# A change to a kernel

A Trainium2 kernel in raw Bass. Each change is traced through the code before it is run; then its result is given, and at the end why.

## The inputs

The reference program's inputs, by name, type and shape:

~~~text
L0_attn_feat_patch: float32 [2, 2048, 256]
L0_attn_ln_w: float32 [256]
L0_attn_ln_b: float32 [256]
L0_attn_in_proj_W: float32 [96, 256]
L0_attn_conv_w: float32 [96, 1, 3]
L0_attn_conv_b: float32 [96]
L0_attn_x_proj_W: float32 [38, 96]
L0_attn_dt_proj_W: float32 [96, 6]
L0_attn_dt_proj_b: float32 [96]
L0_attn_A_log: float32 [96, 16]
L0_attn_D_param: float32 [96]
L0_attn_out_proj_W: float32 [256, 96]
L0_ffn_router_w: float32 [8, 256]
L0_ffn_gate_up_proj: float32 [8, 256, 1024]
L0_ffn_down_proj: float32 [8, 512, 256]
L0_ffn_shared_gate_w: float32 [256, 512]
L0_ffn_shared_up_w: float32 [256, 512]
L0_ffn_shared_down_w: float32 [512, 256]
L0_c: float32 [2, 256]
L0_wmod: float32 [256, 1536]
~~~

## The kernel

This version passes the check below. Parts that the changes do not touch are left out, as marked.

~~~python
import concourse.bass as bass
from concourse import mybir
from contextlib import ExitStack
F32 = mybir.dt.float32
BF16 = mybir.dt.bfloat16
I32 = mybir.dt.int32
ALU = mybir.AluOpType
ACT = mybir.ActivationFunctionType
AX = mybir.AxisListType
P = 128
B, L, D = 2, 2048, 256
DI, NS, RK = 96, 16, 6
E, FF = 8, 512
KD, KF = D // P, FF // P
CH = 512
NC = L // CH
TPC = CH // P
U = B * TPC
NT = B * L // P
D1A = P - DI
D1B = DI - D1A
NA, NB = NS, NS // 2
NTILE = NA + NB
RT = NT + E - 1
SR = 3 * B * NS
EW = KD * 2 * FF + KF * D
EPS = 1e-5
IN_T, IN_HI, GATE, UP, TANH, HID, HID_T, HID_HI, DOWN, RES = 0, 1, 2, 3, 3, 4, 5, 6, 7, 8
FIRST = 15
LAST_SLOTS = FIRST + 3 * (U - 1) + RES + 1
PROJ = {1 + 3 * k: k for k in range(U // 2)}
STATS = 12
CONV, SILU, SPLIT, ABS, LOG_IN, LOG, STEP, STEP_U = 0, 1, 4, 16, 17, 18, 19, 20
ITEM = {2 + 3 * k: k for k in range(5)}
ITEMS = 5
SPLIT_OPS = 7
PRO_SLOTS = STEP_U + 1
assert NTILE == 3 * U
EXPERTS_FROM, EXPERTS_EVERY = 5, 3
GS = 8
SA, CA, GA, SB, CB, GB = range(6)
class Chain:
    def __init__(self, eng, sem):
        self.eng, self.sem, self.off, self.n = eng, sem, 0, 0
        self.met = None
    def inc(self, ins):
        ins.then_inc(self.sem, 1)
        self.n += 1
        return self.n
    def wait(self, n=None):
        self.eng.wait_ge(self.sem, self.off + (self.n if n is None else n))
        if self.met is not None:
            self.eng.sem_inc(self.met, 1)
    def link(self, ins):
        self.inc(ins)
        self.wait()
    def loop(self, base, it, per):
        self.off, self.n = base + it * per, 0
    def end(self, base, per, times):
        assert self.n == per, ("steps of the loop", self.n, per)
        self.off, self.n = 0, base + per * times
def flat(ap):
    return ap.rearrange("p a n -> p (a n)")
def adaln_block(nc, x, lnw, lnb, inW, convw, convb, xW, dtW, dtb, alog, dpar, outW, rW, guW, dnW,
                sgW, suW, sdW, cond, wmod, consts, selc, out):
    ctx = ExitStack()
    with ctx:
        def sb(name, shape, dt=F32):
            return ctx.enter_context(nc.sbuf_tensor(name, shape, dt))
        def sem(name):
            return ctx.enter_context(nc.semaphore(name))
        xs = nc.dram_tensor("xs_sorted", [RT * P, D], F32, kind="Internal").ap()
        ys = nc.dram_tensor("ys_sorted", [RT * P, D], F32, kind="Internal").ap()
        R = sb("R", [P, NT, D])
        H = sb("H", [P, NT, D])
        WR = sb("WR", [P, E * EW])
# ... lines 77 to 80 left out
        MODB = sb("MODB", [P, B, 3, D])
        CST = sb("CST", [P, 2 * P + E * NT + RT])
# ... lines 83 to 93 left out
        st = sb("st", [P, U, 6])
        mv = sb("mv", [P, 2, U, 2])
        rs = sb("rs", [P, 2, U])
        nm = sb("nm", [P, 2, U])
        LG = sb("LG", [P, NT, E])
# ... lines 99 to 105 left out
        at = [0]
        def carve(*shape):
            n = 1
            for s in shape:
                n *= s
            ap = WR[:, at[0]:at[0] + n]
            at[0] += n
            if len(shape) == 1:
                return ap
            names = "abcd"[:len(shape)]
            return ap.rearrange(f"p ({' '.join(names)}) -> p {' '.join(names)}",
                                **{k: v for k, v in zip(names, shape)})
        XIN = carve(2, L + 2)
        MODA = carve(B, 3, D)
# ... lines 120 to 125 left out
        Apar = carve(NTILE)
        state = carve(NTILE)
        lnwc, lnbc = carve(KD), carve(KD)
        bia = carve(2)
        ysb = carve(2, CH)
        sel = carve(NTILE * P // 2).bitcast(BF16).rearrange("p (t c) -> p t c", t=NTILE)
        BsCs = carve(NC * CH).bitcast(BF16).rearrange("p (m a c) -> p m a c", m=NC, a=2)
        cv = carve(2, CH)
        bc = carve(2, CH)
# ... lines 135 to 146 left out
        STG = carve(EW)
        assert at[0] <= E * EW
        at[0] = base_dyn
        z = carve(U, D)
        zT = carve(B, KD, CH)
        assert at[0] <= E * EW
        HF = H[:, :, :].rearrange("p t d -> p (t d)")
        inR = HF[:, 0:3 * D].rearrange("p (k d) -> p k d", k=3)
        xR = HF[:, 768:768 + 6 * P].rearrange("p (m x d) -> p m x d", m=3, x=2)
        dtR = HF[:, 1536:1536 + 2 * B * RK].rearrange("p (x r) -> p x r", x=2)
        outR = HF[:, 1600:1600 + 3 * KD * P].rearrange("p (k m d) -> p k m d", k=KD, m=3)
        rR = HF[:, 2368:2368 + D]
        cT = HF[:, 2624:2624 + KD * B].rearrange("p (k b) -> p k b", k=KD)
        scT = HF[:, 2628:2628 + KD * B].rearrange("p (k b) -> p k b", k=KD)
        cB = HF[:, 2632:2632 + KD * B * P].rearrange("p (k b n) -> p k b n", k=KD, b=B)
        PS = ctx.enter_context(nc.psum_tensor("PS", [P, 8, CH], F32))
        names = ("z0 ex wl ab rt holda holdv holdp x sm wt wm cst ws wr xsz "
                 "d0 dch ach pch a0 t0 e0 w0 b0 m0 m1 "
                 "rv1 sq1 nm1 n1 h1 rv2 sq2 nm2 z1 zt zev xin xev "
                 "cv u dbc drr zz sp r1 dlt bs bb cb da cs sc g st y ye o x1 r0 "
                 "rv3 sq3 nm3 n3 h2 h3 ht htv gu sgs a atp atv y3 r3 lgc "
                 "oh rk pos s1 xr scd xt0 xt1 ht5 htv5 gu5 sg5 a5 at5 atv5 y5 yb5 ysd0 ysd1 fin od").split() + [f"gt{i}" for i in range(GS)] + "pi pv mx gg atl htl atl5 htl5 st00 st01 st10 st11 st20 st21 wh wlg wld wsh wsl spl rld".split()
        S = {n: sem("s_" + n) for n in names}
        WM = HF[:, NT * D - KD * 3 * D * 2:NT * D].rearrange("p (k n) -> p k n", k=KD)
        SELF = WR[:, base_dyn:base_dyn + NTILE * P]
        block = ctx.enter_context(nc.Block())
        def tok(c, u):
            if u < 0:
                c, u = c - 1, u + U
            return (u // TPC) * (NT // B) + c * TPC + u % TPC
        def batch(u):
            return u % U // TPC
        def Rt(c, u):
            return flat(R[:, bass.ds(tok(c, u), 1), :])
        def Ht(c, u):
            return flat(H[:, bass.ds(tok(c, u), 1), :])
        def uu(c, X):
            return XIN[:, X, bass.ds(c * CH, CH)]
        def dl(c, X):
            return flat(H[:, bass.ds(c * TPC + X * TPC // 2, TPC // 2), :])
        def ww(c, X):
            return flat(H[:, bass.ds(NT // B + c * TPC + X * TPC // 2, TPC // 2), :])
        SLOT = [R[:, b * NT // B:b * NT // B + 2 * TPC, :].rearrange("p t d -> p (t d)") for b in range(B)]
        spill = [nc.dram_tensor(f"spill{b}", [P, 2 * TPC * D], F32, kind="Internal").ap() for b in range(B)]
        LATE = (E - 2) * EW // 2
        STAGES = ((SLOT[0], SLOT[1]),
# ... lines 193 to 195 left out
        STAGE = [e % 3 for e in range(E - 2)] + [0, 0]
        def raw(e):
            return STAGES[STAGE[e]]
        def landed(e, part):
            return S[f"st{STAGE[e]}{part}"], 16 * STAGE[:e + 1].count(STAGE[e])
        def wgu(W, k, half):
            return W[:, k * 2 * FF + half * FF:k * 2 * FF + (half + 1) * FF]
        def wdn(W, k):
            return W[:, KD * 2 * FF + k * D:KD * 2 * FF + (k + 1) * D]
        SMALL = [0]
        def walk(slot, c, n, slots=NTILE):
            for j in range(slots):
                slot(c, n, j)
        def lead(pro_slot):
            for j in range(PRO_SLOTS):
                pro_slot(None, 0, j)
        def tile_at(f, j, after):
            u, r = divmod(j - FIRST - after, 3)
            if r != 0 or u >= U or not there(f, u):
                return None
            return u
        def reused(c, i):
            return not isinstance(c, int) or c >= 1 or i >= 2
        def scanned(c):
            return not isinstance(c, int) or c < NC
        def expert_at(c, j):
            e, r = divmod(j - EXPERTS_FROM, EXPERTS_EVERY)
            return e if isinstance(c, int) and c == NC and r == 0 and 0 <= e < E else None
        def proj_in(c, j):
            if scanned(c):
                return PROJ.get(j - 1)
            return j if j < U // 2 else None
        def proj_bank(c, k):
            return 5 if scanned(c) else k
        def there(f, u):
            return not isinstance(f, int) or 0 <= f * U + u < NT
        @block.sync
        def _(sp):
            def small(dst, src):
                sp.dma_start(dst, src).then_inc(S["sm"], 16)
                SMALL[0] += 16
            xv = x.rearrange("b (j p) d -> p b j d", p=P)
            for b in range(B):
                sp.dma_start(R[:, b * NT // B:(b + 1) * NT // B, :], xv[:, b]).then_inc(S["x"], 16)
            sp.dma_start(CST[:, :], consts).then_inc(S["cst"], 16)
            sp.dma_start(SELF[0:SR, :], selc).then_inc(S["cst"], 16)
            sp.dma_start(WM, wmod.rearrange("(k p) n -> p k n", p=P)).then_inc(S["wm"], 16)
# ... lines 243 to 274 left out
            def rows(x_, p0, p1, d0):
                n = p1 - p0
                small(par[p0:p1, x_, 0:3], convw[d0:d0 + n, 0, :])
                small(par[p0:p1, x_, 3:4], convb[d0:d0 + n].rearrange("(p a) -> p a", a=1))
                small(par[p0:p1, x_, 4:5], dtb[d0:d0 + n].rearrange("(p a) -> p a", a=1))
                if not (x_ == 1 and p0 > 0):
                    small(par[p0:p1, x_, 5:6], dpar[d0:d0 + n].rearrange("(p a) -> p a", a=1))
# ... lines 282 to 289 left out
            for t in range(RT):
                sp.dma_start(xs[t * P:(t + 1) * P, :], zero[:, :]).then_inc(S["xsz"], 16)
            sp.wait_ge(S["xev"], 2 * NC)
            for k in range(KD):
                sp.dma_start(wgu(STG, k, 0), sgW[k * P:(k + 1) * P, :]).then_inc(S["ws"], 16)
                sp.dma_start(wgu(STG, k, 1), suW[k * P:(k + 1) * P, :]).then_inc(S["ws"], 16)
            sp.dma_start(STG[:, KD * 2 * FF:EW].rearrange("p (k n) -> p k n", k=KF),
                         sdW.rearrange("(k p) n -> p k n", p=P)).then_inc(S["ws"], 16)
            sp.wait_ge(S["r3"], 2 * U)
            for b in range(B):
                sp.dma_start(spill[b], SLOT[b]).then_inc(S["spl"], 16)
            sp.wait_ge(S["spl"], 16 * B)
            sp.wait_ge(S["x1"], NT)
            sp.wait_ge(S["st"], NC * NTILE)
            for e in range(E):
                before = [d for d in range(e) if STAGE[d] == STAGE[e]]
# ... lines 306 to 318 left out
            def load(t, slot):
                sp.dma_start(tmp[:, slot, :], xs[bass.ds(t * P, P), :]).then_inc(S[f"xt{slot}"], 16)
            def store(t, slot):
                sp.wait_ge(S["yb5"], t + 1)
                sp.dma_start(ys[bass.ds(t * P, P), :], yb[:, slot, :]).then_inc(S[f"ysd{slot}"], 16)
            for t in range(5):
                if t >= 2:
# ... lines 326 to 334 left out
        @block.gpsimd
        def _(gp):
            ch = Chain(gp, S["pch"])
            gp.wait_ge(S["m1"], 1)
            ch.met = S["holdp"]
            b0 = ch.n
            with gp.Fori(0, NC) as c:
                ch.loop(b0, c, 2 * U)
                for u in range(U):
                    gp.wait_ge(S["h1"], c * U + u + 1)
                    gp.sem_inc(S["holdp"], 1)
                    ch.link(nc.gpsimd.tensor_tensor(tmp[:, u % 2, :], Ht(c, u),
# ... lines 347 to 350 left out
            def pro_slot(c, n, j):
                a, k = divmod(j - SPLIT, SPLIT_OPS)
                if a not in (0, 1):
                    return
                q, T_ = B * NS, nc.gpsimd
                if k >= 5 and c is not None:
                    gp.wait_ge(S["st"], c * NTILE + j + 1)
                    gp.sem_inc(S["holdp"], 1)
                src, dst = bc[0:SR, a, :], flat(BsCs[0:SR, bass.ds(n, 1), a, :])
                if k == 0:
                    gp.wait_ge(S["pv"], n * ITEMS + 1 + a)
                    gp.sem_inc(S["holdp"], 1)
                    ch.link(T_.tensor_copy(mid[0:SR, :], src))
                elif k == 1:
                    ch.link(T_.tensor_copy(dst, mid[0:SR, :]))
                elif k == 2:
                    ch.link(T_.tensor_tensor(spl[0:SR, 0, :], src, mid[0:SR, :], ALU.subtract))
                elif k == 3:
                    ch.link(T_.tensor_copy(mid[0:SR, :], spl[0:SR, 0, :]))
                elif k == 4:
                    ch.link(T_.tensor_tensor(spl[0:SR, 1, :], spl[0:SR, 0, :], mid[0:SR, :], ALU.subtract))
                elif k == 5:
                    ch.link(T_.tensor_copy(flat(BsCs[q:2 * q, bass.ds(n, 1), a, :]), mid[q:2 * q, :]))
                else:
                    T_.tensor_copy(flat(BsCs[2 * q:3 * q, bass.ds(n, 1), a, :]), spl[2 * q:3 * q, 1, :]) \
                        .then_inc(S["bs"], 1)
                    gp.wait_ge(S["bs"], n * 2 + a + 1)
                    gp.sem_inc(S["holdp"], 1)
            def scan_tile(c, i):
                gp.wait_ge(S["sc"], c * NTILE + i + 1)
                gp.wait_ge(S["cs"], c * NTILE + i + 1)
                if reused(c, i):
                    gp.wait_ge(S["y"], c * NTILE + i - 1)
                nc.gpsimd.tensor_tensor(g[:, i % 2, :], hs[:, i % 2, :], cs[:, i % 2, :], ALU.mult) \
                    .then_inc(S["g"], 1)
                nc.gpsimd.tensor_copy(state[:, i:i + 1], hs[:, i % 2, CH - 1:CH]).then_inc(S["st"], 1)
            def ffn_input(f, u):
                q = f * U
                gp.wait_ge(S["n3"], q + u + 1)
                gp.sem_inc(S["holdp"], 1)
# ... lines 391 to 393 left out
                    gp.sem_inc(S["holdp"], 1)
# ... lines 395 to 397 left out
                gp.sem_inc(S["holdp"], 1)
# ... lines 399 to 424 left out
            gp.wait_ge(S["pos"], 1)
            gp.wait_ge(S["xsz"], 16 * RT)
            for t in range(NT):
                gp.wait_ge(S["xr"], t + 1)
# ... lines 429 to 439 left out
        def _(act):
            act.wait_ge(S["wm"], 16 * 5)
            nc.scalar.activation(scT[:, :, :], cT[:, :, :], ACT.Silu).then_inc(S["a0"], 1)
            act.wait_ge(S["sm"], SMALL[0])
            nc.scalar.activation(Apar[:, :], Apar[:, :], ACT.Exp).then_inc(S["a0"], 1)
            def root(c, which, rvs, sqs):
                act.wait_ge(S[rvs], c + 1)
                nc.scalar.activation(rs[:, which, :], rs[:, which, :], ACT.Sqrt).then_inc(S[sqs], 1)
            def normed(c, nms):
                act.wait_ge(S[nms], c + 1)
                act.sem_inc(S["holda"], 1)
            with act.Fori(0, NC) as c:
                root(c, 0, "rv1", "sq1")
                normed(c, "nm1")
                for u in range(U):
                    nc.scalar.activation(Ht(c, u), Rt(c, u), ACT.Identity, bias=nm[:, 0, u:u + 1],
                                         scale=rs[:, 0, u:u + 1]).then_inc(S["n1"], 1)
                root(c, 1, "rv2", "sq2")
                normed(c, "nm2")
                for u in range(U):
                    nc.scalar.activation(z[:, u, :], Ht(c, u), ACT.Identity, bias=nm[:, 1, u:u + 1],
                                         scale=rs[:, 1, u:u + 1]).then_inc(S["z1"], 1)
                for b in range(B):
                    act.wait_ge(S["zt"], c * U + (b + 1) * TPC)
                    nc.scalar.activation(flat(zT[:, b, :, :]), flat(PS[:, KD * b:KD * b + KD, :]), ACT.Copy) \
                        .then_inc(S["zev"], 1)
                act.wait_ge(S["xin"], c + 1)
                act.sem_inc(S["holda"], 1)
                for X in range(2):
                    nc.scalar.activation(XIN[:, X, bass.ds(c * CH + 1, CH)], PS[:, 4 + X, :], ACT.Identity,
                                         bias=bia[:, X:X + 1]).then_inc(S["xev"], 1)
            def pro_slot(c, n, j):
                if j == SILU:
                    for X in range(2):
                        act.wait_ge(S["cv"], n * 2 + X + 1)
                        act.sem_inc(S["holda"], 1)
                        nc.scalar.activation(uu(n, X), cv[:, X, :], ACT.Silu, bias=par[:, X, 3:4]).then_inc(S["u"], 1)
                if (k := ITEM.get(j - 1)) is not None:
                    act.wait_ge(S["pi"], n * ITEMS + k + 1)
                    if k < 2:
                        nc.scalar.activation(bc[0:SR, k, :], PS[0:SR, 5, :], ACT.Copy).then_inc(S["pv"], 1)
                    elif k == 2:
                        nc.scalar.activation(dr[0:B * RK, :], PS[0:B * RK, 5, :], ACT.Copy).then_inc(S["pv"], 1)
                    else:
                        nc.scalar.activation(vz[:, k - 3, :], PS[:, 5, :], ACT.Identity, bias=par[:, k - 3, 4:5]) \
                            .then_inc(S["pv"], 1)
                if j == ABS:
                    act.wait_ge(S["pv"], n * ITEMS + ITEMS)
                    for X in range(2):
                        nc.scalar.activation(et[:, X, :], vz[:, X, :], ACT.Abs).then_inc(S["ab"], 1)
                    for X in range(2):
                        act.wait_ge(S["ab"], n * 2 + X + 1)
                        nc.scalar.activation(et[:, X, :], et[:, X, :], ACT.Exp, scale=-1.0).then_inc(S["ex"], 1)
                if j == LOG:
                    for X in range(2):
                        act.wait_ge(S["wl"], n * 2 + X + 1)
                        nc.scalar.activation(cv[:, X, :], cv[:, X, :], ACT.Ln).then_inc(S["sp"], 1)
            def scan_tile(c, i):
                X = int(i >= NA)
# ... lines 499 to 502 left out
                act.sem_inc(S["holda"], 1)
# ... lines 504 to 509 left out
            def rows_in(f, u):
                nc.scalar.activation(Ht(f, u), Rt(f, u), ACT.Identity, bias=nm[:, 0, u % U:u % U + 1],
                                     scale=rs[:, 0, u % U:u % U + 1]).then_inc(S["n3"], 1)
            def ffn_slot(f, j):
                q = f * U
# ... lines 515 to 529 left out
                if (u := tile_at(f, j, IN_T - 4)) is not None and not 0 <= u < 2:
                    rows_in(f, u)
            def high_parts(hi, src, n, half):
                nc.scalar.activation(hi, src, ACT.Copy, scale=0.5 if half else 1.0).then_inc(S[n], 1)
            def split_expert(e):
                if e >= E - 2:
                    act.wait_ge(S["wlg"], E - 2)
                    act.wait_ge(S["wld"], E - 2)
                for m, (lo, n) in enumerate(((0, KD * 2 * FF), (KD * 2 * FF, KF * D))):
                    act.wait_ge(*landed(e, m))
                    high_parts(WRh[:, e * EW + lo:e * EW + lo + n], raw(e)[m][:, 0:n], "wh", m == 1)
            def slot(c, n, j):
                if scanned(c):
                    scan_tile(c, j)
                if n is not None:
                    pro_slot(c, n, j)
                ffn_slot(c - 1, j)
                if (e := expert_at(c, j)) is not None:
                    split_expert(e)
            lead(pro_slot)
            act.wait_ge(S["ws"], 16 * (2 * KD + 1))
            high_parts(WSh[:, 0:KD * 2 * FF], STG[:, 0:KD * 2 * FF], "wsh", False)
            high_parts(WSh[:, KD * 2 * FF:EW], STG[:, KD * 2 * FF:EW], "wsh", True)
# ... lines 553 to 559 left out
            act.wait_ge(S["s1"], 1)
            nc.scalar.activation(S1[:, :], S1[:, :], ACT.Sigmoid).then_inc(S["a0"], 1)
            act.wait_ge(S["a0"], 3)
            act.wait_ge(S["h3"], NT)
            for t in range(NT):
                nc.scalar.activation(H[:, t, :], H[:, t, :], ACT.Copy, scale=S1[:, t:t + 1]).then_inc(S["xr"], 1)
            def step5(s, par_):
                if not isinstance(s, int) or s < RT:
                    act.wait_ge(S["ht5"], s + 1)
                    nc.scalar.activation(flat(hT[:, par_, 0, :, :]), PS[:, 2, 0:D], ACT.Copy).then_inc(S["htv5"], 1)
                if not isinstance(s, int) or 1 <= s <= RT:
                    act.wait_ge(S["gu5"], s)
                    nc.scalar.activation(sg[:, 1 - par_, :], PS[:, 4 * (1 - par_), :], ACT.Tanh, scale=0.5) \
                        .then_inc(S["sg5"], 1)
                if not isinstance(s, int) or 2 <= s <= RT + 1:
                    act.wait_ge(S["at5"], s - 1)
                    nc.scalar.activation(flat(aT[:, par_, 0, :, :]), PS[:, 6, :], ACT.Copy).then_inc(S["atv5"], 1)
# ... lines 577 to 589 left out
        def _(v):
            V = nc.vector
            ch = Chain(v, S["dch"])
            ch.link(V.memset(HF[:, 0:2624], 0.0))
            ch.link(V.memset(XIN[:, :, :], 0.0))
            ch.inc(V.memset(state[:, :], 0.0))
            ch.inc(V.memset(one[:, :], 1.0))
            ch.link(V.memset(par[:, :, :], 0.0))
            V.memset(zero[:, :], 0.0).then_inc(S["z0"], 1)
            v.wait_ge(S["cst"], 32)
            ch.link(V.tensor_copy(sel[0:SR, :, :].rearrange("p t c -> p (t c)"), SELF[0:SR, :]))
            v.wait_ge(S["a0"], 1)
            V.tensor_copy(cB[:, :, :, :], scT[:, :, :].unsqueeze(3).to_broadcast([P, KD, B, P])).then_inc(S["b0"], 1)
            v.wait_ge(S["t0"], 1)
            for m in range(3):
                for k in range(KD):
                    ch.inc(V.tensor_copy(winT[:, m, k, :], PS[:, m // 2, ((m % 2) * KD + k) * P:((m % 2) * KD + k + 1) * P]))
# ... lines 607 to 614 left out
            for k in range(KD):
                ch.inc(V.tensor_copy(wrT[:, k, :], PS[:, 5, (2 + k) * P:(2 + k) * P + E]))
            ch.wait()
            ch.link(V.tensor_copy(wrp[:, 0, :, :], wrT[:, :, :]))
            ch.link(V.tensor_tensor(wrp[:, 1, :, :], wrT[:, :, :], wrp[:, 0, :, :], ALU.subtract))
# ... lines 620 to 622 left out
            for m in range(3):
                for k in range(KD):
                    ch.inc(V.tensor_scalar(winT[:, m, k, :], winT[:, m, k, :], lnwc[:, k:k + 1], None, ALU.mult))
            v.wait_ge(S["m0"], 1)
            for b in range(B):
                for j in range(3):
                    for hf in range(2):
                        m = 2 * j + hf
                        dst = (MODA if m < 3 else MODB)[:, b, m % 3, :]
                        src = PS[:, 3 * b + j, hf * D:(hf + 1) * D]
                        if m in (CA, CB):
                            ch.inc(V.tensor_scalar(dst, src, 1.0, None, ALU.add))
                        else:
                            ch.inc(V.tensor_copy(dst, src))
            ch.wait()
            for gate in (MODA[:, :, GA, :], MODB[:, :, GB - 3, :]):
                sgn = tmp[:, :, :]
                mag = yb[:, :, :]
                ch.inc(V.tensor_scalar(sgn, gate, 0.0, None, ALU.is_ge))
# ... lines 642 to 645 left out
                ch.link(V.tensor_tensor(gate, sgn, mag, ALU.mult))
            v.wait_ge(S["a0"], 2)
            ch.link(V.tensor_scalar(Apar[:, :], Apar[:, :], -0.001, None, ALU.mult))
            v.sem_inc(S["m1"], 1)
            def stats(src, which, c, rvs):
                n0 = ch.n
                for u in range(U):
                    ch.inc(V.bn_stats(st[:, u, :], src(c, u)))
                for u in range(U):
                    ch.wait(n0 + u + 1)
                    ch.inc(V.bn_aggr(mv[:, which, u, :], st[:, u, :]))
                ch.wait()
                ch.link(V.tensor_scalar(rs[:, which, :], mv[:, which, :, 1], EPS, None, ALU.add))
                V.reciprocal(rs[:, which, :], rs[:, which, :]).then_inc(S[rvs], 1)
            def mean_term(which, c, sqs, nms):
                v.wait_ge(S[sqs], c + 1)
                V.scalar_tensor_tensor(nm[:, which, :], mv[:, which, :, 0], -1.0, rs[:, which, :], ALU.mult, ALU.mult) \
                    .then_inc(S[nms], 1)
            v.wait_ge(S["x"], 16 * B)
            ch.met = S["holdv"]
            b0, per = ch.n, 4 * U + 2 + U
            with v.Fori(0, NC) as c:
                ch.loop(b0, c, per)
                stats(Rt, 0, c, "rv1")
                mean_term(0, c, "sq1", "nm1")
                n0 = ch.n
                for u in range(U):
                    v.wait_ge(S["n1"], c * U + u + 1)
                    ch.inc(V.tensor_tensor(Ht(c, u), Ht(c, u), MODA[:, u // TPC, CA, :], ALU.mult))
                for u in range(U):
                    ch.wait(n0 + u + 1)
                    V.tensor_tensor(Ht(c, u), Ht(c, u), MODA[:, u // TPC, SA, :], ALU.add).then_inc(S["h1"], 1)
                v.wait_ge(S["h1"], c * U + U)
                v.sem_inc(S["holdv"], 1)
                stats(Ht, 1, c, "rv2")
                mean_term(1, c, "sq2", "nm2")
            ch.end(b0, per, NC)
            ch.met = None
            v.wait_ge(S["xev"], 2 * NC)
            v.wait_ge(S["r0"], 1)
            def pro_slot(c, n, j):
                if j in (CONV, CONV + 1):
                    X = j - CONV
                    ch.link(V.tensor_scalar(cv[:, X, :], XIN[:, X, bass.ds(n * CH, CH)], par[:, X, 0:1], None, ALU.mult))
                    ch.link(V.scalar_tensor_tensor(cv[:, X, :], XIN[:, X, bass.ds(n * CH + 1, CH)], par[:, X, 1:2],
                                                   cv[:, X, :], ALU.mult, ALU.add))
                    V.scalar_tensor_tensor(cv[:, X, :], XIN[:, X, bass.ds(n * CH + 2, CH)], par[:, X, 2:3],
                                           cv[:, X, :], ALU.mult, ALU.add).then_inc(S["cv"], 1)
                if j == ABS:
                    v.wait_ge(S["pv"], n * ITEMS + ITEMS)
                    for X in range(2):
                        V.tensor_scalar(dl(n, X), vz[:, X, :], 0.0, None, ALU.max).then_inc(S["mx"], 1)
                if j == LOG_IN:
                    for X in range(2):
                        v.wait_ge(S["ex"], n * 2 + X + 1)
                        ch.link(V.tensor_scalar(cv[:, X, :], et[:, X, :], 1.0, None, ALU.add))
                        V.scalar_tensor_tensor(et[:, X, :], cv[:, X, :], -1.0, et[:, X, :], ALU.add, ALU.subtract) \
                            .then_inc(S["wl"], 1)
                if j == STEP:
                    for X in range(2):
                        v.wait_ge(S["mx"], n * 2 + X + 1)
                        v.wait_ge(S["sp"], n * 2 + X + 1)
                        ch.link(V.tensor_tensor(dl(n, X), dl(n, X), cv[:, X, :], ALU.add))
                        V.tensor_tensor(dl(n, X), dl(n, X), et[:, X, :], ALU.subtract).then_inc(S["dlt"], 1)
                if j == STEP_U:
                    for X in range(2):
                        v.wait_ge(S["dlt"], n * 2 + X + 1)
                        v.wait_ge(S["u"], n * 2 + X + 1)
                        ch.inc(V.scalar_tensor_tensor(ww(n, X), dl(n, X), 0.001, uu(n, X), ALU.mult, ALU.mult))
                    ch.wait()
            def y_out(c, X):
                v.wait_ge(S["y"], c * NTILE + (NA if X == 0 else NTILE))
                V.scalar_tensor_tensor(ysb[:, X, :], uu(c, X), par[:, X, 5:6], PS[:, 3, :],
                                       ALU.mult, ALU.add).then_inc(S["ye"], 1)
            def scan_tile(c, i):
                X = int(i >= NA)
                v.wait_ge(S["bb"], c * NTILE + i + 1)
                ch.link(V.tensor_tensor(PS[:, i % 2, :], ww(c, X), PS[:, i % 2, :], ALU.mult))
                v.wait_ge(S["da"], c * NTILE + i + 1)
                if reused(c, i):
                    v.wait_ge(S["g"], c * NTILE + i - 1)
                    v.wait_ge(S["st"], c * NTILE + i - 1)
                V.tensor_tensor_scan(hs[:, i % 2, :], dA[:, i % 2, :], PS[:, i % 2, :], state[:, i:i + 1],
                                     ALU.mult, ALU.add).then_inc(S["sc"], 1)
                if i == NA:
                    y_out(c, 0)
            def proj_slot(c, f, j):
                if j == 0:
                    y_out(f, 1)
                if (k := proj_in(c, j)) is not None:
                    bank = proj_bank(c, k)
                    v.wait_ge(S["o"], f * U + 2 * k + 2)
                    for u in (2 * k, 2 * k + 1):
                        ch.link(V.tensor_tensor(yb[:, u % 2, :], PS[:, bank, (u % 2) * D:(u % 2 + 1) * D],
                                                MODA[:, u // TPC, GA, :], ALU.mult))
                        V.tensor_tensor(Rt(f, u), Rt(f, u), yb[:, u % 2, :], ALU.add).then_inc(S["x1"], 1)
                if j == STATS:
                    v.wait_ge(S["x1"], f * U + U)
# ... lines 744 to 746 left out
                    v.sem_inc(S["holdv"], 1)
# ... lines 748 to 773 left out
            def low_parts(lo, hi, src, n, half):
                V.scalar_tensor_tensor(lo, src, 0.5 if half else 1.0, hi, ALU.mult, ALU.subtract).then_inc(S[n], 1)
            def split_expert(e):
                v.wait_ge(S["wh"], 2 * e + 2)
                if e >= E - 2:
                    v.wait_ge(S["wlg"], E - 2)
                lo, hi = e * EW + KD * 2 * FF, (e + 1) * EW
                low_parts(WRl[:, lo:hi], WRh[:, lo:hi], raw(e)[1][:, 0:KF * D], "wld", True)
            def slot(c, n, j):
                if scanned(c):
                    scan_tile(c, j)
                if n is not None:
                    pro_slot(c, n, j)
                if there(c - 1, 0):
                    proj_slot(c, c - 1, j)
                ffn_slot(c - 1, j)
                if (e := expert_at(c, j)) is not None:
                    split_expert(e)
# ... lines 792 to 833 left out
            for e in range(E):
                ch.inc(V.tensor_tensor_scan(inc_[:, e, :], ones_row, cum[:, e, :], 0.0, ALU.mult, ALU.add))
            ch.wait()
            cmp_ = scr[:, NT * E:2 * NT * E].rearrange("p (e t) -> p e t", e=E)
            nti = yb[:, 0, 64:64 + E]
# ... lines 839 to 859 left out
            def step5(s, par_):
# ... lines 861 to 873 left out
                if not isinstance(s, int) or s >= 3:
                    q = 1 - par_
                    v.wait_ge(S["y5"], s - 2)
                    if not isinstance(s, int) or s >= 5:
                        v.wait_ge(S[f"ysd{q}"], (s - 3) // 2 * 16 if isinstance(s, int) else ysw[0])
                    V.tensor_copy(yb[:, q, :], PS[:, 3, 0:D]).then_inc(S["yb5"], 1)
            ysw = [None]
# ... lines 881 to 893 left out
            for t in range(NT):
                v.wait_ge(S[f"gt{t % GS}"], 16 * (t // GS + 1))
                ch.link(V.tensor_tensor(H[:, t, :], H[:, t, :], MODB[:, t // (NT // B), GB - 3, :], ALU.mult))
                V.tensor_tensor(R[:, t, :], R[:, t, :], H[:, t, :], ALU.add).then_inc(S["fin"], 1)
        @block.tensor
        def _(pe):
            T = nc.tensor
            pe.wait_ge(S["cst"], 32)
            pe.wait_ge(S["sm"], SMALL[0])
            pe.wait_ge(S["z0"], 1)
            for m in range(3):
                for k in range(KD):
# ... lines 906 to 917 left out
            for k in range(KD):
                last = T.transpose(PS[:, 5, (2 + k) * P:(2 + k) * P + E], rR[0:E, k * P:(k + 1) * P], ident[0:E, 0:E])
            last.then_inc(S["t0"], 1)
            pe.wait_ge(S["e0"], 1)
            for X, ms in ((0, (0, 1)), (1, (2,))):
                j, n = 0, len(ms) * KD
                for m in ms:
                    for k in range(KD):
                        last = T.matmul(PS[:, 7, X:X + 1], winT[:, m, k, :], lnbc[:, k:k + 1],
                                        start=(j == 0), stop=(j == n - 1))
                        j += 1
            last.then_inc(S["w0"], 1)
            pe.wait_ge(S["b0"], 1)
            for b in range(B):
                for j in range(3):
                    for k in range(KD):
                        last = T.matmul(PS[:, 3 * b + j, :], cB[:, k, b, :], WM[:, k, j * CH:(j + 1) * CH],
                                        start=(k == 0), stop=(k == KD - 1))
            last.then_inc(S["m0"], 1)
            pe.wait_ge(S["m1"], 1)
            with pe.Fori(0, NC) as c:
                for u in range(U):
                    b, i = u // TPC, u % TPC
                    pe.wait_ge(S["z1"], c * U + u + 1)
                    for k in range(KD):
                        last = T.transpose(PS[:, KD * b + k, i * P:(i + 1) * P], z[:, u, k * P:(k + 1) * P], ident)
                    last.then_inc(S["zt"], 1)
                pe.wait_ge(S["zev"], c * B + B)
                for X, ops in ((0, ((0, 0), (1, 1))), (1, ((2, 1),))):
                    j, n = 0, len(ops) * KD
                    for m, b in ops:
                        for k in range(KD):
                            last = T.matmul(PS[:, 4 + X, :], winT[:, m, k, :], zT[:, b, k, :],
                                            start=(j == 0), stop=(j == n - 1))
                            j += 1
                last.then_inc(S["xin"], 1)
            def pro_slot(c, n, j):
                if (k := ITEM.get(j)) is None:
                    return
                if not isinstance(n, int) or n * ITEMS + k >= 1:
                    pe.wait_ge(S["pv"], n * ITEMS + k)
                if c is not None:
                    if (u := tile_at(c - 1, j - 1, HID)) is not None:
                        pe.wait_ge(S["a"], (c - 1) * U + u + 1)
                    if there(c - 1, 0) and j - 1 in PROJ:
                        pe.wait_ge(S["x1"], (c - 1) * U + 2 * PROJ[j - 1] + 2)
                if k < 3:
                    w, r = ((wxBT, SR), (wxCT, SR), (wxDT, B * RK))[k]
                    if k == 0:
                        pe.wait_ge(S["u"], n * 2 + 2)
                    for X in range(2):
                        last = T.matmul(PS[0:r, 5, :], w[:, X, :], uu(n, X), start=(X == 0), stop=(X == 1))
                else:
                    last = T.matmul(PS[:, 5, :], wdtT[0:B * RK, k - 3, :], dr[0:B * RK, :], start=True, stop=True)
                last.then_inc(S["pi"], 1)
            def bcast_B(c, i):
                if reused(c, i):
                    pe.wait_ge(S["sc"], c * NTILE + i - 1)
                T.matmul(PS[:, i % 2, :], sel[0:SR, i, :], flat(BsCs[0:SR, bass.ds(c, 1), 0, :]), start=True, stop=True) \
                    .then_inc(S["bb"], 1)
            def bcast_C(c, i):
                if not isinstance(c, int) or c + i >= 1:
                    pe.wait_ge(S["cs"], c * NTILE + i)
                T.matmul(PS[:, 2, :], sel[0:SR, i, :], flat(BsCs[0:SR, bass.ds(c, 1), 1, :]), start=True, stop=True) \
                    .then_inc(S["cb"], 1)
            def sum_states(c, i):
                pe.wait_ge(S["g"], c * NTILE + i + 1)
                if i == 0 and there(c - 1, 0):
                    pe.wait_ge(S["ye"], c * 2)
                if i == NA:
                    pe.wait_ge(S["ye"], c * 2 + 1)
                T.matmul(PS[:, 3, :], ident, g[:, i % 2, :],
                         start=(i in (0, NA)), stop=(i in (NA - 1, NTILE - 1))).then_inc(S["y"], 1)
# ... lines 991 to 1016 left out
            def proj_slot(c, f, n, j):
                if (k := PROJ.get(j)) is not None:
                    if k == 0:
                        if n is not None:
                            pe.wait_ge(S["pv"], n * ITEMS)
                    elif n is not None:
                        pe.wait_ge(S["pv"], n * ITEMS + k)
                    else:
                        pe.wait_ge(S["x1"], f * U + 2 * k)
                    if (u := tile_at(f, j, HID)) is not None:
                        pe.wait_ge(S["a"], f * U + u + 1)
                    proj_pair(c, f, k)
            def transposes(bank, src, sname):
                for k in range(KD):
                    last = T.transpose(PS[:, bank, k * P:(k + 1) * P], src[:, k * P:(k + 1) * P], ident)
                last.then_inc(S[sname], 1)
            def product(o, n, lhs, wh, wl):
                for k in range(n):
                    T.matmul(o, lhs[:, 0, k, :], wh(k), start=(k == 0), stop=False)
                    T.matmul(o, lhs[:, 0, k, :], wl(k), start=False, stop=False)
                    last = T.matmul(o, lhs[:, 1, k, :], wh(k), start=False, stop=(k == n - 1))
                return last
            def a_transposes(p, sname):
                for k in range(KF):
                    last = T.transpose(PS[:, 6, k * P:(k + 1) * P], av[:, p, k * P:(k + 1) * P], ident)
                last.then_inc(S[sname], 1)
            def router(p):
                for m in range(KD * 4):
                    last = T.matmul(PS[:, 7, 0:E], hT[:, p, m // 2 % 2, m // 4, :], wrp[:, m % 2, m // 4, :],
                                    start=(m == 0), stop=(m == KD * 4 - 1))
                last.then_inc(S["rt"], 1)
# ... lines 1048 to 1089 left out
            def slot(c, n, j):
                if scanned(c):
                    scan_tile(c, n, j)
                if j == 0 and there(c - 1, 0):
                    sum_states(c - 1, NTILE - 1)
                if not scanned(c) and j < U // 2:
                    proj_pair(c, c - 1, j)
                ffn_slot(c, c - 1, n, j)
                if scanned(c) and there(c - 1, 0):
                    proj_slot(c, c - 1, n, j)
                if n is not None:
                    pro_slot(c, n, j)
# ... lines 1102 to 1120 left out
            def part(W, e, lo, n):
                return W[:, bass.ds(e * EW + lo, n)]
# ... lines 1123 to 1158 left out
_INS = ["L0_attn_feat_patch", "L0_attn_ln_w", "L0_attn_ln_b", "L0_attn_in_proj_W", "L0_attn_conv_w", "L0_attn_conv_b",
# ... lines 1160 to 1162 left out
def _consts():
# ... lines 1164 to 1166 left out
    jrow = np.broadcast_to(np.tile(np.arange(NT, dtype=np.float32) * P, E), (P, E * NT))
    jtile = np.broadcast_to(np.arange(RT, dtype=np.float32), (P, RT))
    cst = np.concatenate([ident, ltri, jrow, jtile], 1)
# ... lines 1170 to 1177 left out
def kernel(**inputs):
    import numpy as np
    import concourse.bacc as bacc
    from concourse.bass_utils import run_bass_kernel_spmd
    nc = bacc.Bacc("TRN2", target_bir_lowering=False, num_devices=1)
    arrays = {f"in_{n}": np.ascontiguousarray(inputs[n]) for n in _INS}
    arrays["in_consts"], arrays["in_sel"] = _consts()
    args = [nc.dram_tensor(n, a.shape, mybir.dt.from_np(a.dtype), kind="ExternalInput").ap() for n, a in arrays.items()]
    o = nc.dram_tensor("out_0", (B, L, D), F32, kind="ExternalOutput").ap()
    adaln_block(nc, *args, o)
    r = run_bass_kernel_spmd(nc, [arrays], core_ids=[0])
    return r.results[0]["out_0"]
~~~

## The check

Each version is built for the chip and then run in the instruction-level simulator with its race detector on. The run must end, and the outputs must be finite and agree with the reference within bounds. A version can fail by a data race, a semaphore race, a deadlock, NaN or inf, wrong values, a read of memory that it has not written, or a refusal by the build. The simulator fills memory that was never written with NaN and refuses most reads of bytes that still belong to an earlier tile.

## Change 1, to the kernel above

~~~diff
--- before.py
+++ after.py
@@ -128,6 +128,10 @@
         lnwc, lnbc = carve(KD), carve(KD)
         bia = carve(2)
         ysb = carve(2, CH)
+        stx = carve(NT, 6)
+        mvx = carve(NT, 2)
+        rsx = carve(NT)
+        nmx = carve(NT)
         sel = carve(NTILE * P // 2).bitcast(BF16).rearrange("p (t c) -> p t c", t=NTILE)
         BsCs = carve(NC * CH).bitcast(BF16).rearrange("p (m a c) -> p m a c", m=NC, a=2)
         cv = carve(2, CH)
@@ -149,25 +153,25 @@
         at[0] = base_dyn
         z = carve(U, D)
         zT = carve(B, KD, CH)
+        cT, scT = carve(KD, B), carve(KD, B)
+        cB = carve(KD, B, P)
         assert at[0] <= E * EW
-        HF = H[:, :, :].rearrange("p t d -> p (t d)")
+        HF = H[:, TPC:NT // B, :].rearrange("p t d -> p (t d)")
         inR = HF[:, 0:3 * D].rearrange("p (k d) -> p k d", k=3)
         xR = HF[:, 768:768 + 6 * P].rearrange("p (m x d) -> p m x d", m=3, x=2)
         dtR = HF[:, 1536:1536 + 2 * B * RK].rearrange("p (x r) -> p x r", x=2)
         outR = HF[:, 1600:1600 + 3 * KD * P].rearrange("p (k m d) -> p k m d", k=KD, m=3)
         rR = HF[:, 2368:2368 + D]
-        cT = HF[:, 2624:2624 + KD * B].rearrange("p (k b) -> p k b", k=KD)
-        scT = HF[:, 2628:2628 + KD * B].rearrange("p (k b) -> p k b", k=KD)
-        cB = HF[:, 2632:2632 + KD * B * P].rearrange("p (k b n) -> p k b n", k=KD, b=B)
+        ROWS_END = 2368 + D
         PS = ctx.enter_context(nc.psum_tensor("PS", [P, 8, CH], F32))
-        names = ("z0 ex wl ab rt holda holdv holdp x sm wt wm cst ws wr xsz "
+        names = ("z0 mev gates ex wl ab rt holda holdv holdp x sm wt wm cst ws wr xsz "
                  "d0 dch ach pch a0 t0 e0 w0 b0 m0 m1 "
                  "rv1 sq1 nm1 n1 h1 rv2 sq2 nm2 z1 zt zev xin xev "
                  "cv u dbc drr zz sp r1 dlt bs bb cb da cs sc g st y ye o x1 r0 "
                  "rv3 sq3 nm3 n3 h2 h3 ht htv gu sgs a atp atv y3 r3 lgc "
                  "oh rk pos s1 xr scd xt0 xt1 ht5 htv5 gu5 sg5 a5 at5 atv5 y5 yb5 ysd0 ysd1 fin od").split() + [f"gt{i}" for i in range(GS)] + "pi pv mx gg atl htl atl5 htl5 st00 st01 st10 st11 st20 st21 wh wlg wld wsh wsl spl rld".split()
         S = {n: sem("s_" + n) for n in names}
-        WM = HF[:, NT * D - KD * 3 * D * 2:NT * D].rearrange("p (k n) -> p k n", k=KD)
+        WM = H[:, NT - KD * 3 * 2:NT, :].rearrange("p (k t) d -> p k (t d)", k=KD)
         SELF = WR[:, base_dyn:base_dyn + NTILE * P]
         block = ctx.enter_context(nc.Block())
         def tok(c, u):
@@ -335,7 +339,7 @@
         @block.gpsimd
         def _(gp):
             ch = Chain(gp, S["pch"])
-            gp.wait_ge(S["m1"], 1)
+            gp.wait_ge(S["gates"], 1)
             ch.met = S["holdp"]
             b0 = ch.n
             with gp.Fori(0, NC) as c:
@@ -440,25 +444,25 @@
         def _(act):
             act.wait_ge(S["wm"], 16 * 5)
             nc.scalar.activation(scT[:, :, :], cT[:, :, :], ACT.Silu).then_inc(S["a0"], 1)
-            act.wait_ge(S["sm"], SMALL[0])
-            nc.scalar.activation(Apar[:, :], Apar[:, :], ACT.Exp).then_inc(S["a0"], 1)
             def root(c, which, rvs, sqs):
                 act.wait_ge(S[rvs], c + 1)
                 nc.scalar.activation(rs[:, which, :], rs[:, which, :], ACT.Sqrt).then_inc(S[sqs], 1)
             def normed(c, nms):
                 act.wait_ge(S[nms], c + 1)
                 act.sem_inc(S["holda"], 1)
-            with act.Fori(0, NC) as c:
-                root(c, 0, "rv1", "sq1")
-                normed(c, "nm1")
+            def normalise_x(c):
+                act.wait_ge(S["nm1"], c * 2 + 2)
+                act.sem_inc(S["holda"], 1)
                 for u in range(U):
                     nc.scalar.activation(Ht(c, u), Rt(c, u), ACT.Identity, bias=nm[:, 0, u:u + 1],
                                          scale=rs[:, 0, u:u + 1]).then_inc(S["n1"], 1)
+            def normalise_h(c):
                 root(c, 1, "rv2", "sq2")
                 normed(c, "nm2")
                 for u in range(U):
                     nc.scalar.activation(z[:, u, :], Ht(c, u), ACT.Identity, bias=nm[:, 1, u:u + 1],
                                          scale=rs[:, 1, u:u + 1]).then_inc(S["z1"], 1)
+            def inputs_out(c):
                 for b in range(B):
                     act.wait_ge(S["zt"], c * U + (b + 1) * TPC)
                     nc.scalar.activation(flat(zT[:, b, :, :]), flat(PS[:, KD * b:KD * b + KD, :]), ACT.Copy) \
@@ -468,6 +472,20 @@
                 for X in range(2):
                     nc.scalar.activation(XIN[:, X, bass.ds(c * CH + 1, CH)], PS[:, 4 + X, :], ACT.Identity,
                                          bias=bia[:, X:X + 1]).then_inc(S["xev"], 1)
+            act.wait_ge(S["rv1"], 1)
+            nc.scalar.activation(rsx[:, :], rsx[:, :], ACT.Sqrt).then_inc(S["sq1"], 1)
+            normalise_x(0)
+            act.wait_ge(S["sm"], SMALL[0])
+            nc.scalar.activation(Apar[:, :], Apar[:, :], ACT.Exp).then_inc(S["a0"], 1)
+            act.wait_ge(S["m0"], 1)
+            act.wait_ge(S["t0"], 1)
+            act.wait_ge(S["m1"], 1)
+            with act.Fori(0, NC - 1) as c:
+                normalise_x(c + 1)
+                normalise_h(c)
+                inputs_out(c)
+            normalise_h(NC - 1)
+            inputs_out(NC - 1)
             def pro_slot(c, n, j):
                 if j == SILU:
                     for X in range(2):
@@ -590,7 +608,7 @@
         def _(v):
             V = nc.vector
             ch = Chain(v, S["dch"])
-            ch.link(V.memset(HF[:, 0:2624], 0.0))
+            ch.link(V.memset(HF[:, 0:ROWS_END], 0.0))
             ch.link(V.memset(XIN[:, :, :], 0.0))
             ch.inc(V.memset(state[:, :], 0.0))
             ch.inc(V.memset(one[:, :], 1.0))
@@ -598,8 +616,66 @@
             V.memset(zero[:, :], 0.0).then_inc(S["z0"], 1)
             v.wait_ge(S["cst"], 32)
             ch.link(V.tensor_copy(sel[0:SR, :, :].rearrange("p t c -> p (t c)"), SELF[0:SR, :]))
+            v.wait_ge(S["x"], 16 * B)
+            n0 = ch.n
+            for t in range(NT):
+                ch.inc(V.bn_stats(stx[:, t, :], R[:, tok(t // U, t % U), :]))
+            for t in range(NT):
+                ch.wait(n0 + t + 1)
+                ch.inc(V.bn_aggr(mvx[:, t, :], stx[:, t, :]))
+            ch.wait()
+            ch.link(V.tensor_scalar(rsx[:, :], mvx[:, :, 1], EPS, None, ALU.add))
+            V.reciprocal(rsx[:, :], rsx[:, :]).then_inc(S["rv1"], 1)
             v.wait_ge(S["a0"], 1)
             V.tensor_copy(cB[:, :, :, :], scT[:, :, :].unsqueeze(3).to_broadcast([P, KD, B, P])).then_inc(S["b0"], 1)
+            v.wait_ge(S["sq1"], 1)
+            ch.link(V.scalar_tensor_tensor(nmx[:, :], mvx[:, :, 0], -1.0, rsx[:, :], ALU.mult, ALU.mult))
+            def stats(src, which, c, rvs):
+                n0 = ch.n
+                for u in range(U):
+                    ch.inc(V.bn_stats(st[:, u, :], src(c, u)))
+                for u in range(U):
+                    ch.wait(n0 + u + 1)
+                    ch.inc(V.bn_aggr(mv[:, which, u, :], st[:, u, :]))
+                ch.wait()
+                ch.link(V.tensor_scalar(rs[:, which, :], mv[:, which, :, 1], EPS, None, ALU.add))
+                V.reciprocal(rs[:, which, :], rs[:, which, :]).then_inc(S[rvs], 1)
+            def mean_term(which, c, sqs, nms):
+                v.wait_ge(S[sqs], c + 1)
+                V.scalar_tensor_tensor(nm[:, which, :], mv[:, which, :, 0], -1.0, rs[:, which, :], ALU.mult, ALU.mult) \
+                    .then_inc(S[nms], 1)
+            def norm_in(c):
+                V.tensor_copy(rs[:, 0, :], rsx[:, bass.ds(c * U, U)]).then_inc(S["nm1"], 1)
+                V.tensor_copy(nm[:, 0, :], nmx[:, bass.ds(c * U, U)]).then_inc(S["nm1"], 1)
+            def modulate(c):
+                n0 = ch.n
+                for u in range(U):
+                    v.wait_ge(S["n1"], c * U + u + 1)
+                    ch.inc(V.tensor_tensor(Ht(c, u), Ht(c, u), MODA[:, u // TPC, CA, :], ALU.mult))
+                for u in range(U):
+                    ch.wait(n0 + u + 1)
+                    V.tensor_tensor(Ht(c, u), Ht(c, u), MODA[:, u // TPC, SA, :], ALU.add).then_inc(S["h1"], 1)
+            def stats_h(c):
+                v.wait_ge(S["h1"], c * U + U)
+                if ch.met is not None:
+                    v.sem_inc(S["holdv"], 1)
+                stats(Ht, 1, c, "rv2")
+                mean_term(1, c, "sq2", "nm2")
+            norm_in(0)
+            v.wait_ge(S["m0"], 1)
+            for b in range(B):
+                for j in range(3):
+                    for hf in range(2):
+                        m = 2 * j + hf
+                        dst = (MODA if m < 3 else MODB)[:, b, m % 3, :]
+                        src = PS[:, 3 * b + j, hf * D:(hf + 1) * D]
+                        if m in (CA, CB):
+                            ch.inc(V.tensor_scalar(dst, src, 1.0, None, ALU.add))
+                        else:
+                            ch.inc(V.tensor_copy(dst, src))
+            ch.wait()
+            v.sem_inc(S["mev"], 1)
+            modulate(0)
             v.wait_ge(S["t0"], 1)
             for m in range(3):
                 for k in range(KD):
@@ -623,18 +699,8 @@
             for m in range(3):
                 for k in range(KD):
                     ch.inc(V.tensor_scalar(winT[:, m, k, :], winT[:, m, k, :], lnwc[:, k:k + 1], None, ALU.mult))
-            v.wait_ge(S["m0"], 1)
-            for b in range(B):
-                for j in range(3):
-                    for hf in range(2):
-                        m = 2 * j + hf
-                        dst = (MODA if m < 3 else MODB)[:, b, m % 3, :]
-                        src = PS[:, 3 * b + j, hf * D:(hf + 1) * D]
-                        if m in (CA, CB):
-                            ch.inc(V.tensor_scalar(dst, src, 1.0, None, ALU.add))
-                        else:
-                            ch.inc(V.tensor_copy(dst, src))
             ch.wait()
+            v.sem_inc(S["m1"], 1)
             for gate in (MODA[:, :, GA, :], MODB[:, :, GB - 3, :]):
                 sgn = tmp[:, :, :]
                 mag = yb[:, :, :]
@@ -646,41 +712,18 @@
                 ch.link(V.tensor_tensor(gate, sgn, mag, ALU.mult))
             v.wait_ge(S["a0"], 2)
             ch.link(V.tensor_scalar(Apar[:, :], Apar[:, :], -0.001, None, ALU.mult))
-            v.sem_inc(S["m1"], 1)
-            def stats(src, which, c, rvs):
-                n0 = ch.n
-                for u in range(U):
-                    ch.inc(V.bn_stats(st[:, u, :], src(c, u)))
-                for u in range(U):
-                    ch.wait(n0 + u + 1)
-                    ch.inc(V.bn_aggr(mv[:, which, u, :], st[:, u, :]))
-                ch.wait()
-                ch.link(V.tensor_scalar(rs[:, which, :], mv[:, which, :, 1], EPS, None, ALU.add))
-                V.reciprocal(rs[:, which, :], rs[:, which, :]).then_inc(S[rvs], 1)
-            def mean_term(which, c, sqs, nms):
-                v.wait_ge(S[sqs], c + 1)
-                V.scalar_tensor_tensor(nm[:, which, :], mv[:, which, :, 0], -1.0, rs[:, which, :], ALU.mult, ALU.mult) \
-                    .then_inc(S[nms], 1)
-            v.wait_ge(S["x"], 16 * B)
+            v.sem_inc(S["gates"], 1)
             ch.met = S["holdv"]
-            b0, per = ch.n, 4 * U + 2 + U
-            with v.Fori(0, NC) as c:
+            b0, per = ch.n, 2 * U + 1 + U
+            with v.Fori(0, NC - 1) as c:
                 ch.loop(b0, c, per)
-                stats(Rt, 0, c, "rv1")
-                mean_term(0, c, "sq1", "nm1")
-                n0 = ch.n
-                for u in range(U):
-                    v.wait_ge(S["n1"], c * U + u + 1)
-                    ch.inc(V.tensor_tensor(Ht(c, u), Ht(c, u), MODA[:, u // TPC, CA, :], ALU.mult))
-                for u in range(U):
-                    ch.wait(n0 + u + 1)
-                    V.tensor_tensor(Ht(c, u), Ht(c, u), MODA[:, u // TPC, SA, :], ALU.add).then_inc(S["h1"], 1)
-                v.wait_ge(S["h1"], c * U + U)
-                v.sem_inc(S["holdv"], 1)
-                stats(Ht, 1, c, "rv2")
-                mean_term(1, c, "sq2", "nm2")
-            ch.end(b0, per, NC)
+                norm_in(c + 1)
+                stats_h(c)
+                modulate(c + 1)
+                v.wait_ge(S["z1"], c * U + U)
+            ch.end(b0, per, NC - 1)
             ch.met = None
+            stats_h(NC - 1)
             v.wait_ge(S["xev"], 2 * NC)
             v.wait_ge(S["r0"], 1)
             def pro_slot(c, n, j):
@@ -899,6 +942,14 @@
         def _(pe):
             T = nc.tensor
             pe.wait_ge(S["cst"], 32)
+            pe.wait_ge(S["b0"], 1)
+            for b in range(B):
+                for j in range(3):
+                    for k in range(KD):
+                        last = T.matmul(PS[:, 3 * b + j, :], cB[:, k, b, :], WM[:, k, j * CH:(j + 1) * CH],
+                                        start=(k == 0), stop=(k == KD - 1))
+            last.then_inc(S["m0"], 1)
+            pe.wait_ge(S["mev"], 1)
             pe.wait_ge(S["sm"], SMALL[0])
             pe.wait_ge(S["z0"], 1)
             for m in range(3):
@@ -927,13 +978,6 @@
                                         start=(j == 0), stop=(j == n - 1))
                         j += 1
             last.then_inc(S["w0"], 1)
-            pe.wait_ge(S["b0"], 1)
-            for b in range(B):
-                for j in range(3):
-                    for k in range(KD):
-                        last = T.matmul(PS[:, 3 * b + j, :], cB[:, k, b, :], WM[:, k, j * CH:(j + 1) * CH],
-                                        start=(k == 0), stop=(k == KD - 1))
-            last.then_inc(S["m0"], 1)
             pe.wait_ge(S["m1"], 1)
             with pe.Fori(0, NC) as c:
                 for u in range(U):
~~~

### Trace

1. Hunks in order.
   - Carves `stx`, `mvx`, `rsx`, `nmx` in WR, 32·(6+2+1+1) = 320 words.
   - `cT`, `scT`, `cB` move from H to WR after `z`, `zT`. `HF` becomes H tokens 4..15, and `WM` is written as H tokens 20..31.
   - New semaphores `mev`, `gates`. Pool waits `gates` instead of `m1`.
   - ACT: one Sqrt over `rsx`, `normalise_x(0)` early, Apar Exp later, waits on m0/t0/m1, a loop of NC-1 trips, then a peeled tail.
   - DVE: all x statistics up front, `norm_in`, MOD evacuation moved before the `t0` work, `m1` earlier, `gates` later, a loop of 3 trips with `per` = 2U+1+U, and a final `stats_h`.
   - PE: the modulation matmuls (banks 0..5) move first, followed by a wait on `mev`.

2. H layout. `tok(0,u)` gives 0..3 and 16..19. `HF` has 12·256 = 3072 words and ROWS_END = 2624, so it fits. `WM` needs 2·1536 = 3072 words, which is 12 tokens, `H[:, 20:32]`; the view `(k t) d -> k (t d)` gives [P,2,1536]. Chunk 0 touches neither. Chunk 1 is tokens 4..7 and 20..23, on top of both. Can `normalise_x(1)` overwrite them early? ACT executes `act.wait_ge(S["m0"], 1)` (WM readers done) and `act.wait_ge(S["t0"], 1)` (row transposes done) before the loop. Closed; DVE's `modulate(1)` waits n1 >= 9 and up, after those writes.

3. WR layout. `z` is 8·256 = 2048 words and `zT` 2·2·512 = 2048, so `cT` starts at base_dyn+4096. `SELF` ends at base_dyn+24·128 = 3072, so there is no overlap with `cT`. `cT`, `scT`, `cB` end at base_dyn+4624. `cB` is read only by the m0 matmuls. Scan buffers or `STG` may share its bytes, but DVE, ACT and sync reach those only after `xev`, which follows m0. The total of the carves cannot be formed, because some carves and the line setting base_dyn are left out; base_dyn itself grows by 1280 bytes. The offset 320 keeps the `sel` bitcast on whole words.

4. Up-front statistics. `v.wait_ge(S["x"], 16 * B)` precedes 32 `bn_stats` on `R[:, tok(t // U, t % U), :]`. Each `bn_aggr` waits n0+t+1. `ch.wait()`, the linked add, then the reciprocal increments rv1. ACT waits rv1 >= 1, takes the root and increments sq1; DVE waits sq1 >= 1 before `nmx`, which is linked. Index order: slot c·8+u holds tok(c,u), and `norm_in` reads `bass.ds(c * U, U)`: 0..7, then 8..15, last 24..31. In bounds. SBUF fp32 operands are legal for VectorE.

5. Start order, tested for a cycle. ACT: wm, Silu (a0=1), rv1, root, nm1 >= 2. DVE: x, rv1, a0 >= 1, cB (b0), sq1, `norm_in(0)` (nm1=2), m0. PE: cst, b0, matmuls, m0, then mev. DVE evacuates MODA/MODB, `ch.wait()`, and sends mev. Nothing there waits on a later event. Exp (a0=2) follows `sm` and `normalise_x(0)`; DVE asks a0 >= 2 after m1. Printed sync lines issue x, cst and WM with no wait in front. What lines 243 to 274 wait for is left out.

6. PSUM. Modulation fills banks 3b+j = 0..5. The transposes then write the same banks. Is there a conflict with DVE's evacuation? `pe.wait_ge(S["mev"], 1)` stands between, and `mev` follows `ch.wait()` on every evacuation. The later loop transposes into banks 0..3 wait m1, which follows the winT evacuations and scaling under `ch.wait()`. Closed for the printed reads; lines 607 to 614 and 620 to 622 are left out. The bank 7 products stay between e0 and w0. PE's WM data is ordered by wm → Silu → a0 → b0.

7. Chunk 0. ACT writes H tokens 0..3, 16..19, with n1 rising 1..8. `modulate(0)` waits n1 >= u+1, multiplies by CA, then adds after `ch.wait(n0 + u + 1)`; h1 reaches 8. MODA's CA and SA were written before the wait for mev. R for ACT is covered through nm1 and DVE's x wait.

8. Loop trip 0: DVE `norm_in(1)` overwrites rs[:,0], nm[:,0]. Does ACT still read them? `modulate(0)` waited n1 >= 8, so all eight reads ended. nm1 becomes 4, and ACT asks 1·2+2 = 4. Both copies must have finished, since 4 needs both. `stats_h(0)`: h1 >= 8, rv2=1, ACT root, sq2=1, nm2=1, z1 to 8. `modulate(1)` asks n1 9..16, produced by ACT before it asks rv2. DVE gets to rv2 without needing n1 beyond 8. No cycle. DVE waits z1 >= 8.

9. Trip 1: `stats_h(1)` rewrites st, mv[:,1], rs[:,1], nm[:,1]. ACT's chunk 0 reads ended by z1 >= 8; the previous mean term fed nm2, so its read of mv ended too. Trip 2 waits z1 >= 24 at its end. The tail `stats_h(3)` asks h1 >= 32: 8 from the prologue plus 24. ACT's tail asks rv2 >= 4 and nm2 >= 4, which it supplies. The z1 wait has no `holdv` increment behind it before the branch. Could that lose it? It is an ordinary `wait_ge` in DVE's stream, ahead of the next trip's copies, so the order stands.

10. Chain counts. Per trip: 8 bn_stats + 8 bn_aggr + 1 link + 8 multiplies = 25 = 2·8+1+8. `norm_in` and the adds are not counted. `end(b0, per, 3)` matches, and the tail runs with offset 0.

11. ACT and PE per chunk. `inputs_out(c)` waits all zt of c before the next z overwrite. xin(c) guards zT, and PE's zev(c+1) wait comes after ACT's xev(c) in its strict FIFO. PE still expects z1 and zev for four trips: 3 in the loop plus one tail. xev ends at 8 = 2·NC.

12. Pool and gates. `tmp`, `yb` and GA are worked on after m1. Pool, which writes `tmp`, now waits `gates`, sent after linked steps. Whatever Pool does to R (lines 347 to 350 left out) comes after h1 of that tile, which follows n1, and the all-R statistics ended before rv1. Does ACT read Apar before its -0.001 scaling? That link precedes DVE's first rv2, for which ACT waits. Closed.

13. Semaphores: 129 names, under the 256 on the core, of which some are reserved. nm1, n1, h1 and z1 each rise from one engine and are monotone.

14. Weighing: no fault follows from the printed lines. The riskiest new access is ACT's `normalise_x(1)` over the old WM and weight rows, closed by the m0, t0 and m1 waits. Next is DVE's reuse of rs[:,1], closed by the z1 wait. What remains is the unseen space sum and the hidden sync lines. The forecast is a pass.

Verdict before the run: it passes the check (chance of passing: 80 in 100).

### Result

The version passed the check.

## Why change 1 passed

A near version failed with a data race:

~~~text
RaceCondition: Single-core race (core 0)
WRITE(rs) without proper synchronization with prior op READ(rs) which is Activation instruction #21, but this WRITE is only synchronized with Activation instructions through #20.
Prior Instruction I-1922 : ACT Activation out=[dt.float32@WR_set+18718:[[24576, 128], [1, 256]]] in=[dt.float32@H_set:R[Activation_tmp_1920][[8192, 128], [1, 256]], dt.float32@nm_set+8:[[16, 128], [1, 1]], dt.float32@rs_set+8:[[16, 128], [1, 1]], 0] func=ActivationFunctionType.Identity  update:S[s_z1]++1
[cut]
~~~

From that version to this one:

~~~diff
--- before.py
+++ after.py
@@ -721,4 +721,5 @@
                 stats_h(c)
                 modulate(c + 1)
+                v.wait_ge(S["z1"], c * U + U)
             ch.end(b0, per, NC - 1)
             ch.met = None
~~~

The weak place is `rs[:, 1, :]`. `stats_h(c + 1)` rewrites it while ACT's `normalise_h(c)` may still read it as `scale=rs[:, 1, u:u + 1]`. In the old loop ACT issued the n1 group of chunk c+1 after the z1 group of chunk c. DVE's wait on n1 in the next trip therefore also covered the z1 reads, since ACT is a strict FIFO. The change issues `normalise_x(c + 1)` before `normalise_h(c)`, so n1 no longer says anything about those reads. `v.wait_ge(S["z1"], c * U + U)` replaces that cover.

The near version lacks just this line. Its message fits the count of ACT instructions: Silu 1, Sqrt over `rsx` 2, eight for chunk 0 to 10, Exp 11, eight for chunk 1 to 19, root Sqrt 20, first z activation 21. DVE had waited sq2 (through #20); #21 reads `rs_set+8`, which is `rs[:, 1, 0]`. The message does not print the write; it is likely the `tensor_scalar` of `stats_h(1)`, as `norm_in` writes only `rs[:, 0, :]`. The last trip waits z1 >= 24, which covers the peeled `stats_h(NC - 1)`.

Rule: an overwrite by another engine must wait for an event that shows the last reader complete. It comes from the message; the skill pages give the FIFO.

On a chip. No chip run of this version is shown, and a pass in the simulator leaves that open.

The trace in hindsight. Step 9 decided it: it names st, mv, rs and nm and closes the reads by z1 >= 8, and step 14 ranks this reuse second. Step 3 is false where it says they "end at base_dyn+4624": cT 4, scT 4 and cB 512 after 4096 give base_dyn+4616; the verdict is untouched. The 25 steps per trip and 129 semaphores recount correctly. The pass settles the space sum left open in step 3, and that the hidden lines in steps 5, 6 and 12 bring no reported race or deadlock in this build. Steps 3, 5, 6 and 12 rested partly on left-out lines.

To carry over. When a software-pipelined loop moves one group of reads behind another on an engine, recheck every overwrite that relied on the old order, and find a wait that covers the last reader itself, such as one on its semaphore or on that of a later compute instruction of its engine.
